# A change to a kernel

A Trainium2 kernel in raw Bass. Each change is traced through the code before it is run; then its result is given, and at the end why.

## The inputs

From the reference program:

~~~python
kernel_name = 'mk_early_fusion_d1_tok_img1024_r4_0a5bd6'
~~~

The reference program's inputs, by name, type and shape:

~~~text
x: float32 [32, 64, 256, 4]
txt: float32 [32, 128, 256]
L0_tok_Wq_w: float32 [64, 64]
L0_tok_Wq_b: float32 [64]
L0_tok_Wk_w: float32 [64, 64]
L0_tok_Wk_b: float32 [64]
L0_tok_Wv_w: float32 [64, 64]
L0_tok_Wv_b: float32 [64]
L0_tok_w_bias: float32 [256, 256]
L0_tok_out_w: float32 [256, 256]
L0_tok_out_b: float32 [256]
L0_tok_ln_g: float32 [256]
L0_tok_ln_b: float32 [256]
L0_tok_local_mask: bool [256, 256]
L0_attn_Wq: float32 [256, 256]
L0_attn_bq: float32 [256]
L0_attn_Wk: float32 [256, 256]
L0_attn_bk: float32 [256]
L0_attn_Wv: float32 [256, 256]
L0_attn_bv: float32 [256]
L0_attn_Wo: float32 [256, 256]
L0_attn_bo: float32 [256]
L0_attn_temperature: float32 []
L0_attn_landmark_idx: int32 [64]
L0_ffn_W1: float32 [256, 1024]
L0_ffn_b1: float32 [1024]
L0_ffn_A1: float32 [3, 256, 8]
L0_ffn_B1: float32 [3, 8, 1024]
L0_ffn_R1: float32 [256, 3]
L0_ffn_W2: float32 [1024, 256]
L0_ffn_b2: float32 [256]
L0_ffn_A2: float32 [3, 1024, 8]
L0_ffn_B2: float32 [3, 8, 256]
L0_ffn_R2: float32 [1024, 3]
~~~

## The kernel

This version passes the check below. Parts that the changes do not touch are left out, as marked.

~~~python
from contextlib import ExitStack
import concourse.bass as bass
import numpy as np
from concourse import mybir
ALU = mybir.AluOpType
# ... lines 6 to 11 stand in the diff
N = 32
C, L, HT = 64, 256, 4
M = C * HT
NT = 3
T = NT * P
HA, DA = 16, 16
NL = 64
R = DA + 1
F = 1024
FC = F // P
# ... lines 22 to 27 stand in the diff
REG = 1e-6
def constants(slots):
    hpc = P // slots
    chunks = HA // hpc
    p = np.arange(P)
    col = np.arange(P)
    bd = np.zeros((P, chunks // 2, P), np.float32)
# ... lines 35 to 41 left out
        self.s, self.pair, self.par = s, pair, par
class Signal:
    def __init__(self, sem, per=1):
        self.sem, self.per = sem, per
def wait(eng, signal, x, i=None, back=0):
    count = (x.s - back) * signal.per + (signal.per if i is None else i + 1)
    if isinstance(count, int) and count <= 0:
        return
    eng.wait_ge(signal.sem, count)
def wait_dma(eng, sems, x, back=0):
# ... lines 52 to 55 left out
def idle(block, *engines):
    for name in engines:
        {"tensor": block.tensor, "scalar": block.scalar, "gpsimd": block.gpsimd}[name](lambda eng: None)
def pipeline(eng, stages, peel=4):
    def turn(t, pair, u):
        for skew, step in stages:
            if isinstance(t, int) and not 0 <= t - skew < N:
                continue
            step(Sample(t - skew, pair + (u - skew) // 2, (u - skew) % 2))
    for t in range(peel):
        turn(t, t // 2, t % 2)
    with eng.Fori(peel // 2, N // 2) as pair:
        for u in range(2):
            turn(pair * 2 + u, pair, u)
    for t in range(N, N + peel - 2):
        turn(t, t // 2, t % 2)
class Ring:
    def __init__(self, order, free, banks):
        assert len(order) % NB == 0, len(order)
        self.order, self.free, self.banks = order, free, banks
        self.place = {job[:2]: n for n, job in enumerate(order)}
    def bank(self, stage, i=0):
        return self.banks[self.place[stage, i] % NB]
    def wait(self, eng, stage, i, x, waited=()):
        n = self.place[stage, i]
        own = self.order[n][2]
        turn, back = x.s + own, 0
        while True:
# ... lines 84 to 91 left out
            if before in waited and own - back - skew <= 0:
# ... lines 93 to 95 left out
def landmark_tables(nc, ins, slots, t):
    hpc = P // slots
    with ExitStack() as ctx, nc.Block() as block:
        def sb(name, shape, dt=F32):
            return ctx.enter_context(nc.sbuf_tensor(f"{name}_{slots}", shape, dt))
# ... lines 101 to 118 left out
        product = t.semaphore("tables_product")
        loads = [(t.ident[:, :], ins["ident"]), (t.bd[:, :, :], ins[f"bd{slots}"]),
# ... lines 121 to 127 left out
        def _(sy):
            for dst, src in loads:
                sy.dma_start(dst, src).then_inc(loaded, 16)
        @block.vector
        def _(ve):
# ... lines 133 to 137 left out
            ve.wait_ge(loaded, 16 * len(loads))
# ... lines 139 to 152 left out
            ve.wait_ge(product, 1)
# ... lines 154 to 161 left out
            ve.wait_ge(product, 2)
# ... lines 163 to 172 left out
        def _(pe):
            pe.wait_ge(link_sem, known["first"])
            pe.matmul(t.banks[0][0:NL, 0:1], tri[:, 1, :], first[:, :], start=True, stop=True).then_inc(product, 1)
            pe.wait_ge(link_sem, known["all"])
            pe.matmul(t.banks[2][:, 0:2], spread[:, :, :].rearrange("p h k -> p (h k)"), both[:, :],
                      start=True, stop=True)
            for c in range(NT):
                mm = pe.matmul(t.banks[1][:, c * slots:(c + 1) * slots], hot[:, c * P:(c + 1) * P],
                               pick[:, 0:slots], start=True, stop=True, skip_group_check=True)
            mm.then_inc(product, 1)
def count_tokens(nc, ins, number):
    with ExitStack() as ctx, nc.Block() as block:
        def sb(name, shape, dt=F32):
            return ctx.enter_context(nc.sbuf_tensor(name, shape, dt))
# ... lines 187 to 198 left out
        def _(sy):
            sy.dma_start(idx[:, :], ins["idx"]).then_inc(loaded, 16)
            sy.dma_start(lower[:, :, :].rearrange("a i j -> a (i j)"), ins["lower"]).then_inc(loaded, 16)
        @block.vector
        def _(ve):
# ... lines 204 to 232 left out
    link(ve.scalar_tensor_tensor(out=gap, in0=gap, scalar=0.25, in1=gap, op0=ALU.mult, op1=ALU.mult))
# ... lines 234 to 237 left out
    for _ in range(3):
        link(ve.tensor_tensor(w, y, y, ALU.mult))
        link(ve.scalar_tensor_tensor(out=w, in0=w, scalar=-0.5, in1=v, op0=ALU.mult, op1=ALU.mult))
        link(ve.scalar_tensor_tensor(out=y, in0=w, scalar=1.5, in1=y, op0=ALU.add, op1=ALU.mult))
    ve.scalar_tensor_tensor(out=neg, in0=total, scalar=-0.5, in1=y, op0=ALU.mult, op1=ALU.mult)\
        .then_inc(made.sem, 1)
def systems_phase(nc, ins, t, slots, spill):
    hpc = P // slots
    CH = HA // hpc
    CPO = CH // 2
    TL = T + slots
    TB = max(1, CH * P // 512)
    TW = CH * P // TB
    ZB = 1 if slots == SMALL else 2
    CZ = CH // ZB
    sfx = f"_{slots}"
    with ExitStack() as ctx, nc.Block() as block:
        def sb(name, shape, dt=F32):
            return ctx.enter_context(nc.sbuf_tensor("a_" + name + sfx, shape, dt))
        def sem(name):
            return t.semaphore("a_" + name)
# ... lines 259 to 270 left out
        X = sb("x", [C + 1, 2, L, HT])
# ... lines 272 to 279 left out
        XN = sb("xn", [P, 2, NT, M])
        XT = sb("xt", [P, 2, TL])
        KT, KS = sb("kt", [P, 2, TL]), sb("ks", [P, 2, TL])
        QT, QS = sb("qt", [P, 2, T]), sb("qs", [P, 2, T])
        VA = sb("va", [P, 2, NT, HA, R])
        LL, LS = sb("ll", [P, CH, P]), sb("ls", [P, CH, P])
# ... lines 286 to 291 left out
        Z = sb("z", [P, 2, CH, R])
        W = sb("w", [P, 2, CH, slots])
        order = ([("kv", 0, 0), ("kv", 1, 0), ("q", 0, 0)] + [("t", i, 2) for i in range(NT * TB)]
# ... lines 295 to 299 left out
        ready = {s: Signal(sem("ready_" + s), n) for s, n in per.items()}
        free = {s: Signal(sem("free_" + s), n) for s, n in per.items()}
        ring = Ring(order, free, t.banks)
        weights = sem("weights")
        mask_ready = sem("mask_ready")
        ew_ready = sem("ew_ready")
        ones_set = sem("ones_set")
# ... lines 307 to 330 left out
        loads = [(wkv[:, :], ins["wkv"]), (wq[:, :], ins["wq_tok"]), (res[:, :, :], ins["res"]),
                 (ow[:, :, :], ins["ow"]), (ew[:, :, :], ins["w_bias"]), (mask8[:, :, :], ins["mask"]),
                 (ln_g[:, :], ins["ln_g"].broadcast_to([P, M])), (ln_b[:, :], ins["ln_b"].broadcast_to([P, M])),
                 (bv[:, :], ins["bv"].broadcast_to([P, M])), (ba["q"][:, :], ins["bq"]), (ba["k"][:, :], ins["bk"])]
# ... lines 335 to 369 left out
        def _(pe):
            def kv(i):
                def step(x):
                    wait_dma(pe, x_loaded, x)
                    ring.wait(pe, "kv", i, x)
                    o = ring.bank("kv", i)[:, :].rearrange("p (a n) -> p a n", a=2)
                    for h in range(HT):
                        mm = pe.matmul(o[:, :, h * C:(h + 1) * C], X[:, x.par, i * P:(i + 1) * P, h],
                                       wkv[:, :].rearrange("p (a n) -> p a n", a=2), start=True, stop=True,
                                       skip_group_check=True)
                    mm.then_inc(ready["kv"].sem, 1)
                return step
            def q(i):
                def step(x):
                    ring.wait(pe, "q", i, x)
                    for h in range(HT):
                        mm = pe.matmul(ring.bank("q")[(h % 2) * C:(h % 2 + 1) * C, (h // 2) * L:(h // 2 + 1) * L],
                                       wq[:, :], X[:, x.par, :, h], start=True, stop=True, skip_group_check=True)
                    mm.then_inc(ready["q"].sem, 1)
                return step
            def mix(stage, which):
                def step(x):
                    wait(pe, free["kv"] if which else ek_made, x)
                    ring.wait(pe, stage, 0, x)
                    for hp in range(2):
                        for sc in range(2):
                            mm = pe.matmul(ring.bank(stage)[:, hp * L:(hp + 1) * L],
                                           EK[:, x.par, sc, which, hp * P:(hp + 1) * P], ew[:, sc, :],
                                           start=(sc == 0), stop=(sc == 1), skip_group_check=True)
                    mm.then_inc(ready[stage].sem, 1)
# ... lines 400 to 414 left out
            def xt(i):
                def step(x):
                    wait(pe, xn_made, x)
                    ring.wait(pe, "xt", i, x)
                    o = ring.bank("xt", i)
                    for c in range(NT):
                        pe.transpose(o[:, c * P:(c + 1) * P], XN[:, x.par, c, i * P:(i + 1) * P], t.ident[:, :])
                    for c in range(NT):
                        mm = pe.matmul(o[:, T:T + P], XN[:, x.par, c, i * P:(i + 1) * P], t.gather[:, c, :],
                                       start=(c == 0), stop=(c == NT - 1), skip_group_check=True)
                    mm.then_inc(ready["xt"].sem, 1)
                return step
            def project(stage, i):
                w, width = (wa["k"], TL) if stage == "ak" else (wa["q"], T)
                def step(x):
                    wait(pe, free["xt"], x)
                    ring.wait(pe, stage, i, x, ("xt",))
                    for kc in range(2):
                        mm = pe.matmul(ring.bank(stage, i)[:, 0:width], w[:, kc, i * P:(i + 1) * P],
                                       XT[:, kc, 0:width], start=(kc == 0), stop=(kc == 1))
                    mm.then_inc(ready[stage].sem, 1)
                return step
            def v(i):
                def step(x):
                    ring.wait(pe, "v", i, x)
                    for kc in range(2):
                        mm = pe.matmul(ring.bank("v", i)[:, 0:M], XT[:, kc, i * P:(i + 1) * P], wa["v"][:, kc, :],
                                       start=(kc == 0), stop=(kc == 1))
                    mm.then_inc(ready["v"].sem, 1)
                return step
            def ln(i):
                def step(x):
                    wait(pe, ls_made, x)
                    ring.wait(pe, "ln", i, x)
                    for c in range(CH):
                        mm = pe.matmul(ring.bank("ln")[:, c:c + 1], LS[:, c, :], t.ones[:, :], start=True,
                                       stop=True, skip_group_check=True)
                    mm.then_inc(ready["ln"].sem, 1)
                return step
            def distance(stage, i):
                src, sq, width, made = (KT, KS, TL, "ak") if stage == "ck" else (QT, QS, T, "aq")
                def step(x):
                    wait(pe, free[made], x)
                    wait(pe, ll_made, x)
                    ring.wait(pe, stage, i, x, (made,))
                    o = ring.bank(stage, i)[:, 0:width]
                    pe.matmul(o, LL[:, i, :], src[:, i // CPO, 0:width], start=True, stop=False)
                    pe.matmul(o, t.bd[:, i % CPO, :], sq[:, i // CPO, 0:width], start=False, stop=True)\
                        .then_inc(ready[stage].sem, 1)
                return step
            def turned(i):
                c, b = i // TB, i % TB
                def step(x):
                    wait(pe, pk_made, x)
                    ring.wait(pe, "t", i, x)
                    for n in range(TW // P):
                        mm = pe.transpose(ring.bank("t", i)[:, n * P:(n + 1) * P],
                                          PK[:, x.par, b * (TW // P) + n, c * P:(c + 1) * P], t.ident[:, :])
                    mm.then_inc(ready["t"].sem, 1)
                return step
            def z(i):
                def step(x):
# ... lines 477 to 479 left out
                    for n in range(CZ):
                        c = i * CZ + n
                        for k in range(NT):
                            mm = pe.matmul(ring.bank("z", i)[:, n * hpc * R:(n + 1) * hpc * R],
# ... lines 484 to 496 left out
        def _(act):
# ... lines 498 to 523 left out
            def take_xt(x):
                for i in range(2):
                    wait(act, ready["xt"], x, i)
                    wait(act, ready["v"], x, back=1)
                    act.activation(XT[:, i, :], ring.bank("xt", i)[:, 0:TL], ACT.Copy).then_inc(free["xt"].sem, 1)
# ... lines 529 to 548 left out
            def take_ln(x):
                wait(act, ready["ln"], x)
                wait(act, free["cq"], x, back=1)
                act.activation(LN[:, :], ring.bank("ln")[:, 0:CH], ACT.Copy).then_inc(free["ln"].sem, 1)
# ... lines 553 to 567 left out
        def _(po):
            po.memset(VA[:, :, :, :, DA:R], 1.0).then_inc(ones_set, 1)
            po.wait_ge(weights, 16 * len(loads))
            def affine(x):
                wait(po, free["h"], x)
                wait(po, xn_made, x, back=2)
                wait_dma(po, h_stored, x, back=2)
                po.tensor_tensor(H[:, x.par, 0:2, :], H0[:, :, :], ln_g[:, :].unsqueeze(1).broadcast_to([P, 2, M]),
                                 ALU.mult).then_inc(hg_made.sem, 1)
                wait(po, hg_made, x)
                wait_dma(po, txt_loaded, x)
                po.tensor_tensor(H[:, x.par, 0:2, :], H[:, x.par, 0:2, :],
                                 ln_b[:, :].unsqueeze(1).broadcast_to([P, 2, M]), ALU.add).then_inc(h_made.sem, 1)
            def system(x):
                wait(po, pk_made, x)
                wait_dma(po, w_stored, x, back=2)
# ... lines 584 to 586 left out
                wait(po, w0_made, x)
                po.tensor_tensor(W[:, x.par, :, :], W[:, x.par, :, :],
                                 t.regd[:, :].unsqueeze(1).broadcast_to([P, CH, slots]), ALU.add).then_inc(w_made.sem, 1)
            pipeline(po, [(0, affine), (1, system)])
        @block.vector
        def _(ve):
            ve.wait_ge(weights, 16 * len(loads))
            ve.tensor_copy(maskf[:, :, :], mask8[:, :, :].bitcast(U8)).then_inc(mask_ready, 1)
            ve.wait_ge(mask_ready, 1)
            ve.tensor_tensor(maskf[:, :, :], maskf[:, :, :], ew[:, :, :], ALU.mult).then_inc(mask_ready, 1)
            ve.wait_ge(ones_set, 1)
            def v_exp_k(x):
                for i in range(2):
                    wait(ve, ek_made, x, i)
                    wait(ve, ready["num"], x, back=2)
                    ve.tensor_tensor(EK[:, x.par, i, 1, :], EK[:, x.par, i, 0, :], ring.bank("kv", i)[:, M:2 * M],
                                     ALU.mult).then_inc(free["kv"].sem, 1)
            def y(x):
# ... lines 605 to 607 left out
                ve.scalar_tensor_tensor(out=DE[:, :, :], in0=EQ[:, x.par, :, :], scalar=1.0,
                                        in1=ring.bank("den")[:, :].rearrange("p (a l) -> p a l", a=2),
                                        op0=ALU.add, op1=ALU.mult).then_inc(free["den"].sem, 1)
# ... lines 611 to 632 left out
            def landmarks(x):
# ... lines 634 to 636 left out
                for i in range(CH):
                    ve.scalar_tensor_tensor(
# ... lines 639 to 641 left out
                        op0=ALU.mult, op1=ALU.mult).then_inc(ll_made.sem, 1)
# ... lines 643 to 669 left out
            def right_sides(x):
                for i in range(ZB):
# ... lines 672 to 676 left out
                    ve.tensor_tensor(ZM[:, :, :, :],
                                     ring.bank("z", i)[:, 0:CZ * hpc * R].rearrange("p (c h r) -> p c h r", c=CZ, h=hpc),
                                     t.bz[:, :, :].unsqueeze(1).broadcast_to([P, CZ, hpc, R]), ALU.mult)\
# ... lines 680 to 682 left out
                    own = Z[:, x.par, i * CZ:(i + 1) * CZ, :]
                    ve.tensor_reduce(own, ZM[:, :, :, :].rearrange("p c h r -> p c r h"), AX_X, ALU.add)\
                        .then_inc(zr_made.sem, 1)
                    wait(ve, zr_made, x, i)
# ... lines 687 to 693 stand in the diff
    sfx = f"_{slots}"
    with ExitStack() as ctx, nc.Block() as block:
        def sb(name, shape, dt=F32):
            return ctx.enter_context(nc.sbuf_tensor("s_" + name + sfx, shape, dt))
        def sem(name):
            return t.semaphore("s_" + name)
        A = sb("a", [P, GB, rows, slots])
# ... lines 701 to 704 left out
        PR = sb("pr", [P, GB, rows, slots]) if slots == SMALL else \
            sb("pr", [P, GB, (rows + 1) * (rows + 1) // 4])
        RD = sb("rd", [P, GB, rows])
        loaded = sem("loaded")
# ... lines 709 to 715 stand in the diff
        y_sys = spill.y.rearrange("(g p k) r -> p g (k r)", p=P, k=slots)
        @block.sync
        def _(sy):
            def batch(turn, first=False):
# ... lines 720 to 723 left out
                             w_sys[:, bass.ds(turn * GB, GB), :]).then_inc(loaded, 16)
                sy.dma_start(ZL[:, :, :, :].rearrange("p g k r -> p g (k r)"),
                             z_sys[:, bass.ds(turn * GB, GB), :]).then_inc(loaded, 16)
# ... lines 727 to 737 stand in the diff
                n = [0]
                def link(instruction):
                    n[0] += 1
# ... lines 741 to 743 left out
                link(ve.tensor_copy(A[:, :, slots:rows, :], ZL[:, :, :, :].rearrange("p g k r -> p g r k")))
# ... lines 745 to 779 left out
def output_phase(nc, ins, out, t, slots, spill):
    hpc = P // slots
    CH = HA // hpc
    sfx = f"_{slots}"
    with ExitStack() as ctx, nc.Block() as block:
        def sb(name, shape, dt=F32):
# ... lines 786 to 819 stand in the diff
        free = {s: Signal(sem("free_" + s), n) for s, n in per.items()}
        ring = Ring(order, free, t.banks)
        weights = sem("weights")
        ones_set = sem("ones_set")
# ... lines 824 to 827 left out
        yy_made = Signal(sem("yy_made"), 1)
        hb_made = Signal(sem("hb_made"), 1)
        norm_made = Signal(sem("norm_made"), 2 * NT)
# ... lines 831 to 843 stand in the diff
                sy.dma_start(dst, src).then_inc(weights, 16)
            def load(x):
                wait(sy, ready["o"], x, back=2)
                sy.dma_start(PQ[:, x.par, :, :].rearrange("p c m -> p (c m)"),
                             spill.pq[bass.ds(x.s, 1)].rearrange("n p k -> p (n k)")).then_inc(pq_loaded[x.par], 16)
                wait(sy, yy_made, x, back=2)
                sy.dma_start(YL[:, x.par, :, :],
                             spill.y[bass.ds(x.s * (HA * slots), HA * slots), :].rearrange("(q p) r -> p q r", p=P))\
                    .then_inc(y_loaded[x.par], 16)
                wait(sy, free["w"], x, back=2)
                sy.dma_start(H[:, x.par, :, :].rearrange("p c m -> p (c m)"),
                             spill.h[bass.ds(x.s, 1)].rearrange("n p k -> p (n k)")).then_inc(h_loaded[x.par], 16)
# ... lines 856 to 863 left out
        def _(pe):
            def o(i):
                def step(x):
                    wait_dma(pe, pq_loaded, x)
                    wait(pe, yy_made, x)
                    ring.wait(pe, "o", i, x)
                    for c in range(CH):
                        mm = pe.matmul(ring.bank("o", i)[:, c * hpc * R:(c + 1) * hpc * R],
                                       PQ[:, x.par, c, i * P:(i + 1) * P],
                                       YY[:, x.par, c, :, :].rearrange("p h r -> p (h r)"), start=True, stop=True,
                                       skip_group_check=True)
                    mm.then_inc(ready["o"].sem, 1)
                return step
            def turn(stage, i, src, made):
                def step(x):
                    wait(pe, made, x)
                    ring.wait(pe, stage, i, x)
                    for c in range(NT):
                        mm = pe.transpose(ring.bank(stage, i)[:, c * P:(c + 1) * P], src[:, c, i * P:(i + 1) * P],
                                          t.ident[:, :])
                    mm.then_inc(ready[stage].sem, 1)
                return step
            def w(i):
# ... lines 887 to 895 stand in the diff
                def step(x):
                    wait(pe, free["xt"], x)
                    ring.wait(pe, "r", i, x, ("xt",))
# ... lines 899 to 905 stand in the diff
            def g(n):
                stage = ("g1", "g2")[n]
                def step(x):
# ... lines 909 to 949 stand in the diff
            pipeline(pe, stages)
        @block.scalar
        def _(act):
            act.wait_ge(weights, 16 * len(loads))
            def take_g(n):
# ... lines 955 to 979 stand in the diff
                wait(act, ready["xt"], x, back=1)
                for i in range(NT):
                    act.activation(XN[:, i, :], H2[:, x.par, i, :], ACT.Identity, bias=RS[:, 1, i:i + 1],
                                   scale=RS[:, 0, i:i + 1]).then_inc(xn_made.sem, 1)
            def exp(n):
                def step(x):
                    b = gate_buffers[n]
                    wait(act, logits[n], x)
# ... lines 988 to 999 stand in the diff
                wait(po, ready["o"], x, back=2)
                po.tensor_tensor(YY[:, x.par, :, :, :], YL[:, x.par, :, :].unsqueeze(2).broadcast_to([P, CH, hpc, R]),
                                 t.bz[:, :, :].unsqueeze(1).broadcast_to([P, CH, hpc, R]), ALU.mult)\
                    .then_inc(yy_made.sem, 1)
            def add_bias(x):
                wait_dma(po, h_loaded, x)
                po.tensor_tensor(H[:, x.par, :, :], H[:, x.par, :, :], bo[:, :].unsqueeze(1).broadcast_to([P, NT, M]),
                                 ALU.add).then_inc(hb_made.sem, 1)
            pipeline(po, [(0, spread), (0, add_bias)])
# ... lines 1009 to 1015 stand in the diff
                    b = ring.bank("o", i)[:, 0:HA * R].rearrange("p (h r) -> p h r", h=HA)
                    ve.tensor_scalar(NM[:, i, :], b[:, :, DA], 1e-10, None, ALU.max).then_inc(norm_made.sem, 1)
                    wait(ve, norm_made, x, 2 * i)
                    ve.reciprocal(NR[:, i, :], NM[:, i, :]).then_inc(norm_made.sem, 1)
                    wait(ve, norm_made, x, 2 * i + 1)
                    wait(ve, ready["ot"], x, back=1)
                    ve.tensor_tensor(O[:, i, :].rearrange("p (h d) -> p h d", h=HA), b[:, :, 0:DA],
                                     NR[:, i, :].unsqueeze(2).broadcast_to([P, HA, DA]), ALU.mult)\
                        .then_inc(free["o"].sem, 1)
                return step
            def finish(x):
                for i in range(NT):
                    wait(ve, lora_added, x, i)
# ... lines 1029 to 1040 stand in the diff
                wait(ve, free["y"], x, back=2)
                for i in range(NT):
                    wait(ve, ready["w"], x, i)
                    ve.tensor_tensor(H2[:, x.par, i, :], H[:, x.par, i, :], ring.bank("w", i)[:, 0:M], ALU.add)\
# ... lines 1045 to 1051 left out
            def shift(n):
                def step(x):
                    b = gate_buffers[n]
                    wait(ve, exps[n], x, back=1)
                    if n == 0:
# ... lines 1057 to 1060 left out
                        ve.tensor_tensor(b["d"][:, :, :], p, b["mx"][:, :].unsqueeze(2).broadcast_to([P, NT, E]),
                                         ALU.subtract).then_inc(logits[n].sem, 1)
# ... lines 1063 to 1071 left out
            def gate(n):
                def step(x):
                    b = gate_buffers[n]
# ... lines 1075 to 1077 left out
                    ve.reciprocal(b["rec"][:, :], b["sum"][:, :]).then_inc(gates[n].sem, 1)
                    wait(ve, gates[n], x, 1)
                    ve.scalar_tensor_tensor(out=b["gate"][:, :, :], in0=b["e"][:, :, :], scalar=1.0 / RK,
                                            in1=b["rec"][:, :].unsqueeze(2).broadcast_to([P, NT, E]),
# ... lines 1082 to 1103 stand in the diff
class Spill:
    pass
def computation(nc, ins, out, banks, semaphore, slots):
    hpc = P // slots
    CH = HA // hpc
    with ExitStack() as ctx:
        def sb(name, shape):
            return ctx.enter_context(nc.sbuf_tensor(f"{name}_{slots}", shape, F32))
        t, spill = Tables(banks, semaphore), Spill()
        t.ident = sb("ident", [P, P])
# ... lines 1114 to 1121 left out
        spill.h = nc.dram_tensor(f"h_spill_{slots}", (N, P, NT * M), F32, kind="Internal").ap()
        spill.pq = nc.dram_tensor(f"pq_spill_{slots}", (N, P, CH * T), F32, kind="Internal").ap()
        spill.w = nc.dram_tensor(f"w_spill_{slots}", (N * HA * slots, slots), F32, kind="Internal").ap()
        spill.z = nc.dram_tensor(f"z_spill_{slots}", (N * HA * slots, R), F32, kind="Internal").ap()
# ... lines 1126 to 1132 stand in the diff
        banks = [ctx.enter_context(nc.psum_tensor(f"bank{i}", [P, 512], F32)) for i in range(NB)]
        number = ctx.enter_context(nc.sbuf_tensor("number", [1, 1], I32))
        count_tokens(nc, ins, number)
        semaphores = {}
        def semaphore(name):
            if name not in semaphores:
                semaphores[name] = ctx.enter_context(nc.semaphore(name))
            return semaphores[name]
        tokens = nc.values_load(number[0:1, 0:1], min_val=1, max_val=NL)
        with nc.If(tokens <= SMALL):
            computation(nc, ins, out, banks, semaphore, SMALL)
        with nc.Else():
            computation(nc, ins, out, banks, semaphore, NL)
def kernel(x, txt, L0_tok_Wq_w, L0_tok_Wq_b, L0_tok_Wk_w, L0_tok_Wk_b, L0_tok_Wv_w, L0_tok_Wv_b, L0_tok_w_bias,
# ... lines 1147 to 1153 left out
    def rows(w):
        w = a(w)
        return w.reshape(w.shape[0] // P, P, w.shape[1]).transpose(1, 0, 2)
    def experts(w):
        w = a(w)
        return w.transpose(1, 0, 2).reshape(w.shape[1], -1)
    one = np.ones((1, L * HT), np.float32)
    res = np.zeros((C + 1, HT, P), np.float32)
    for h in range(HT):
        own = slice(h % 2 * C, (h % 2 + 1) * C)
        res[:C, h, own], res[C, h, own] = np.eye(C), a(L0_tok_out_b)[h * C:(h + 1) * C]
    low = np.tril(np.ones((NL, NL), np.float32), -1)
    arrays = {
        "x": a(x).reshape(N, C, L * HT),
        "txt": a(txt),
        "wkv": np.concatenate([np.concatenate([a(L0_tok_Wk_w).T, a(L0_tok_Wv_w).T], 1),
                               np.concatenate([a(L0_tok_Wk_b), a(L0_tok_Wv_b)])[None]], 0),
        "wq_tok": np.concatenate([a(L0_tok_Wq_w).T, a(L0_tok_Wq_b)[None]], 0),
        "res": res,
        "ow": rows(L0_tok_out_w),
        "w_bias": rows(a(L0_tok_w_bias).T),
        "mask": rows(a(L0_tok_local_mask).T).copy().view(np.int32),
        "ln_g": a(L0_tok_ln_g)[None], "ln_b": a(L0_tok_ln_b)[None], "one_row": one,
        "wa_q": rows(a(L0_attn_Wq).T), "wa_k": rows(a(L0_attn_Wk).T), "wa_v": rows(a(L0_attn_Wv).T),
        "bq": a(L0_attn_bq).reshape(2, P).T, "bk": a(L0_attn_bk).reshape(2, P).T, "bv": a(L0_attn_bv)[None],
# ... lines 1179 to 1187 stand in the diff
    for slots in (SMALL, NL):
        arrays[f"bd{slots}"], arrays[f"bz{slots}"], arrays[f"diag{slots}"] = constants(slots)
    nc = _bacc.Bacc("TRN2", target_bir_lowering=False, num_devices=1)
    ins = {}
    feeds = {}
    for name, array in arrays.items():
        array = np.ascontiguousarray(array)
        feeds[f"in_{name}"] = array
        ins[name] = nc.dram_tensor(f"in_{name}", array.shape, mybir.dt.from_np(array.dtype), kind="ExternalInput").ap()
# ... lines 1197 to 1199 left out
~~~

## The check

Each version is built for the chip and then run in the instruction-level simulator with its race detector on. The run must end, and the outputs must be finite and agree with the reference within bounds. A version can fail by a data race, a semaphore race, a deadlock, NaN or inf, wrong values, a read of memory that it has not written, or a refusal by the build. The simulator fills memory that was never written with NaN and refuses most reads of bytes that still belong to an earlier tile.

## Change 1, to the kernel above

~~~diff
--- before.py
+++ after.py
@@ -6,6 +6,7 @@
 ACT = mybir.ActivationFunctionType
 F32 = mybir.dt.float32
 I32 = mybir.dt.int32
+FR = mybir.dt.float32r
 U8 = mybir.dt.uint8
 AX_X = mybir.AxisListType.X
 P = 128
@@ -22,6 +23,8 @@
 E, RK = 3, 8
 ER = E * RK
 GATED = ER + E
+GE = GATED + GATED % 2
+G3 = 32
 NB = 8
 SMALL = 16
 EPS = 1e-5
@@ -687,7 +690,12 @@
                     ve.tensor_scalar(own, own, t.reg[:, 1:2], None, ALU.mult).then_inc(z_made.sem, 1)
             pipeline(ve, [(0, v_exp_k), (2, take_turned), (0, y), (2, right_sides), (1, landmarks), (0, stats1),
                           (1, take_v), (1, clamp), (0, stats2)])
-def solve_phase(nc, t, slots, spill):
+def product(pe, out, operands, start, stop):
+    passes = [(a[:, u], b[:, v]) for a, b in operands for u, v in ((0, 0), (0, 1), (1, 0))]
+    for n, (a, b) in enumerate(passes):
+        mm = pe.matmul(out, a, b, start=start and n == 0, stop=stop and n == len(passes) - 1)
+    return mm
+def solve_phase(nc, ins, t, slots, spill):
     GB = N * HA // P if slots == SMALL else 1
     TURNS = N * HA // P // GB
     rows = slots + R
@@ -709,7 +717,18 @@
         moved = sem("moved")
         stored = sem("stored")
         link_sem = sem("step")
-        idle(block, "tensor", "scalar", "gpsimd")
+        idle(block, "tensor")
+        wo = sb("wo", [P, 2, M])
+        w1 = sb("w1", [P, 2, F])
+        w2 = sb("w2", [P, FC, M + GE])
+        lora_b = sb("lora_b", [3 * G3, F + M])
+        weights = sem("weights")
+        high = sem("high")
+        low_made = sem("low_made")
+        loads = [(w1[:, :, :], ins["w1"]), (w2[:, :, :], ins["w2"]), (wo[:, :, :], ins["wo"]),
+                 (lora_b[:, :], ins["lora_b"])]
+        splits = [(w1[:, :, :], t.w1[:, 0, :, :], t.w1[:, 1, :, :]), (w2[:, :, :], t.w2[:, 0, :, :], t.w2[:, 1, :, :]),
+                  (wo[:, :, :], t.wo[:, 0, :, :], t.wo[:, 1, :, :])]
         STEPS = 9 * slots - 6
         w_sys = spill.w.rearrange("(g p k) j -> p g (k j)", p=P, k=slots)
         z_sys = spill.z.rearrange("(g p k) r -> p g (k r)", p=P, k=slots)
@@ -727,11 +746,28 @@
                 sy.wait_ge(moved, turn + 1)
                 sy.dma_start(y_sys[:, bass.ds(turn * GB, GB), :],
                              YO[:, :, :, :].rearrange("p g k r -> p g (k r)")).then_inc(stored, 16)
+            for dst, src in loads:
+                sy.dma_start(dst, src).then_inc(weights, 16)
             batch(0, first=True)
             if TURNS > 1:
                 with sy.Fori(1, TURNS) as turn:
                     batch(turn)
             sy.wait_ge(stored, TURNS * 16)
+        @block.scalar
+        def _(act):
+            act.wait_ge(weights, 16 * len(loads))
+            for whole, hi, lo in splits:
+                act.activation(hi, whole, ACT.Copy).then_inc(high, 1)
+            act.activation(t.lora_b[:, :], lora_b[:, :], ACT.Copy).then_inc(high, 1)
+        @block.gpsimd
+        def _(po):
+            for n, (whole, hi, lo) in enumerate(splits):
+                po.wait_ge(high, n + 1)
+                po.tensor_tensor(lo, whole, hi, ALU.subtract).then_inc(low_made, 1)
+                po.wait_ge(low_made, n + 1)
+            po.wait_ge(high, len(splits) + 1)
+            low = slice(G3, 2 * G3)
+            po.tensor_tensor(t.lora_b[low, :], lora_b[low, :], t.lora_b[low, :], ALU.subtract)
         @block.vector
         def _(ve):
             def batch(turn):
@@ -786,34 +822,31 @@
             return ctx.enter_context(nc.sbuf_tensor("b_" + name + sfx, shape, dt))
         def sem(name):
             return t.semaphore("b_" + name)
-        wo = sb("wo", [P, 2, M])
+        wo, w1, w2, lo_b = t.wo, t.w1, t.w2, t.lora_b
         bo = sb("bo", [P, M])
-        w1 = sb("w1", [P, 2, F])
         r1 = sb("r1", [P, 2, P])
-        b1 = sb("b1", [ER + 1, F])
-        w2 = sb("w2", [P, FC, M + GATED])
-        b2 = sb("b2", [ER + 1, M])
         PQ = sb("pq", [P, 2, CH, T])
         YL = sb("yl", [P, 2, CH, R])
         YY = sb("yy", [P, 2, CH, hpc, R])
         NM = sb("nm", [P, NT, HA])
         NR = sb("nr", [P, NT, HA])
         O = sb("o", [P, NT, M])
-        OT = sb("ot", [P, 2, T])
+        OT = sb("ot", [P, 2, 2, T], FR)
         H = sb("h", [P, 2, NT, M])
         H2 = sb("h2", [P, 2, NT, M])
         ST, RS = sb("st", [P, NT, 6]), sb("rs", [P, 6, NT])
         XN = sb("xn", [P, NT, M])
-        XT = sb("xt", [P, 2, 2, T])
-        HID = sb("hid", [P, 2, FC, T])
+        XF = sb("xf", [P, 2, T])
+        XT = sb("xt", [P, 2, 2, 2, T], FR)
+        HID = sb("hid", [P, 2, 2, FC, T], FR)
         gate_buffers = [{n: sb(f"{n}{i}", shape) for n, shape in
                          (("mx", [P, NT]), ("d", [P, NT, E]), ("e", [P, NT, E]), ("sum", [P, NT]),
-                          ("rec", [P, NT]), ("gate", [P, NT, E]), ("zg", [P, NT, ER + 1]))} for i in range(2)]
-        ZT = [sb(f"zt{i}", [ER + 1, T]) for i in range(2)]
+                          ("rec", [P, NT]), ("gate", [P, NT, E]), ("zg", [P, NT, 3, G3]))} for i in range(2)]
+        ZT = [sb(f"zt{i}", [3 * G3, T], FR) for i in range(2)]
         OUT = sb("out", [P, 2, NT, M])
-        order = [("o", 0, 0), ("g2", 0, 2), ("o", 1, 0), ("o", 2, 0), ("even", 0, 1), ("odd", 0, 1),
-                 ("ot", 0, 0), ("ot", 1, 0), ("even", 1, 1), ("odd", 1, 1), ("w", 0, 0), ("w", 1, 0), ("w", 2, 0),
-                 ("even", 2, 1), ("odd", 2, 1), ("even", 3, 1), ("xt", 0, 0), ("xt", 1, 0), ("odd", 3, 1),
+        order = [("o", 0, 0), ("g2", 0, 2), ("o", 1, 0), ("o", 2, 0), ("hid", 0, 1), ("hid", 1, 1),
+                 ("ot", 0, 0), ("ot", 1, 0), ("hid", 2, 1), ("hid", 3, 1), ("w", 0, 0), ("w", 1, 0), ("w", 2, 0),
+                 ("hid", 4, 1), ("hid", 5, 1), ("hid", 6, 1), ("xt", 0, 0), ("xt", 1, 0), ("hid", 7, 1),
                  ("r", 0, 0), ("y", 0, 1), ("y", 1, 1), ("y", 2, 1), ("g1", 0, 0)]
         per = {stage: sum(1 for job in order if job[0] == stage) for stage, _, _ in order}
         ready = {s: Signal(sem("ready_" + s), n) for s, n in per.items()}
@@ -831,13 +864,17 @@
         stat = Signal(sem("stat"), NT)
         rs_made = Signal(sem("rs_made"), RSQRT_STEPS)
         xn_made = Signal(sem("xn_made"), NT)
+        ot_high = Signal(sem("ot_high"), 2)
+        xf_made = Signal(sem("xf_made"), 2)
+        xt_high = Signal(sem("xt_high"), 2)
+        hid_high = Signal(sem("hid_high"), FC)
+        zt_high = [Signal(sem(f"zt_high{i}"), 1) for i in range(2)]
         lora_added = Signal(sem("lora_added"), NT)
         logits = [Signal(sem("logits0"), 2), Signal(sem("logits1"), 2 * NT)]
         exps = [Signal(sem(f"exps{i}"), 1) for i in range(2)]
         gates = [Signal(sem(f"gates{i}"), 3) for i in range(2)]
         gated = [free["r"], Signal(sem("gated1"), NT)]
-        loads = [(wo[:, :, :], ins["wo"]), (bo[:, :], ins["bo"].broadcast_to([P, M])), (w1[:, :, :], ins["w1"]),
-                 (r1[:, :, :], ins["r1"]), (b1[:, :], ins["b1"]), (w2[:, :, :], ins["w2"]), (b2[:, :], ins["b2"])]
+        loads = [(bo[:, :], ins["bo"].broadcast_to([P, M])), (r1[:, :, :], ins["r1"])]
         @block.sync
         def _(sy):
             for dst, src in loads:
@@ -887,9 +924,8 @@
                 def step(x):
                     wait(pe, free["ot"], x)
                     ring.wait(pe, "w", i, x, ("ot",))
-                    for kc in range(2):
-                        mm = pe.matmul(ring.bank("w", i)[:, 0:M], OT[:, kc, i * P:(i + 1) * P], wo[:, kc, :],
-                                       start=(kc == 0), stop=(kc == 1))
+                    mm = product(pe, ring.bank("w", i)[:, 0:M],
+                                 [(OT[:, :, kc, i * P:(i + 1) * P], wo[:, :, kc, :]) for kc in range(2)], True, True)
                     mm.then_inc(ready["w"].sem, 1)
                 return step
             def r(i):
@@ -899,7 +935,7 @@
                     for c in range(NT):
                         for kc in range(2):
                             mm = pe.matmul(ring.bank("r")[:, c * P:(c + 1) * P],
-                                           XT[:, x.par, kc, c * P:(c + 1) * P], r1[:, kc, :],
+                                           XF[:, kc, c * P:(c + 1) * P], r1[:, kc, :],
                                            start=(kc == 0), stop=(kc == 1), skip_group_check=True)
                     mm.then_inc(ready["r"].sem, 1)
                 return step
@@ -909,41 +945,38 @@
                     wait(pe, gated[n], x)
                     ring.wait(pe, stage, 0, x)
                     for c in range(NT):
-                        mm = pe.transpose(ring.bank(stage)[0:ER + 1, c * P:(c + 1) * P],
-                                          gate_buffers[n]["zg"][:, c, :], t.ident[:, :])
+                        mm = pe.matmul(ring.bank(stage)[0:3 * G3, c * P:(c + 1) * P],
+                                       gate_buffers[n]["zg"][:, c, :, :].rearrange("p u g -> p (u g)"),
+                                       t.ident[:, :], start=True, stop=True, skip_group_check=True)
                     mm.then_inc(ready[stage].sem, 1)
                 return step
-            def hid(stage, i):
-                f = 2 * i + (stage == "odd")
+            def hid(i):
                 def step(x):
                     wait(pe, free["xt"], x)
-                    ring.wait(pe, stage, i, x, ("xt",))
-                    o = ring.bank(stage, i)[:, 0:T]
-                    for kc in range(2):
-                        pe.matmul(o, w1[:, kc, f * P:(f + 1) * P], XT[:, x.par, kc, :], start=(kc == 0), stop=False)
+                    ring.wait(pe, "hid", i, x, ("xt",))
+                    own = slice(i * P, (i + 1) * P)
+                    product(pe, ring.bank("hid", i)[:, 0:T],
+                            [(w1[:, :, kc, own], XT[:, x.par, :, kc, :]) for kc in range(2)], True, False)
                     wait(pe, free["g1"], x)
-                    pe.matmul(o, b1[:, f * P:(f + 1) * P], ZT[0][:, :], start=False, stop=True)\
-                        .then_inc(ready[stage].sem, 1)
+                    pe.matmul(ring.bank("hid", i)[:, 0:T], lo_b[:, own], ZT[0][:, :], start=False, stop=True)\
+                        .then_inc(ready["hid"].sem, 1)
                 return step
             def y(i):
                 def step(x):
-                    wait(pe, free["even"], x)
-                    wait(pe, free["odd"], x)
-                    ring.wait(pe, "y", i, x, ("odd", "even",))
-                    for f in range(FC):
-                        mm = pe.matmul(ring.bank("y", i)[:, 0:M + GATED], HID[:, x.par, f, i * P:(i + 1) * P],
-                                       w2[:, f, :], start=(f == 0), stop=(f == FC - 1))
-                    mm.then_inc(ready["y"].sem, 1)
+                    wait(pe, free["hid"], x)
+                    ring.wait(pe, "y", i, x, ("hid",))
+                    product(pe, ring.bank("y", i)[:, 0:M + GE],
+                            [(HID[:, x.par, :, f, i * P:(i + 1) * P], w2[:, :, f, :]) for f in range(FC)],
+                            True, True).then_inc(ready["y"].sem, 1)
                 return step
             def lora(x):
                 wait(pe, free["g2"], x)
                 for i in range(NT):
-                    pe.matmul(ring.bank("y", i)[:, 0:M], ZT[1][:, i * P:(i + 1) * P], b2[:, :], start=False,
+                    pe.matmul(ring.bank("y", i)[:, 0:M], ZT[1][:, i * P:(i + 1) * P], lo_b[:, F:F + M], start=False,
                               stop=True, skip_group_check=True).then_inc(lora_added.sem, 1)
             step_of = {"o": o, "ot": lambda i: turn("ot", i, O, free["o"]), "w": w,
                        "xt": lambda i: turn("xt", i, XN, xn_made), "r": r, "y": y,
-                       "g1": lambda i: g(0), "g2": lambda i: g(1),
-                       "even": lambda i: hid("even", i), "odd": lambda i: hid("odd", i)}
+                       "g1": lambda i: g(0), "g2": lambda i: g(1), "hid": hid}
             stages = [(skew, step_of[stage](i)) for stage, i, skew in order]
             stages.insert(4, (2, lora))
             pe.wait_ge(weights, 16 * len(loads))
@@ -955,25 +988,29 @@
                 def step(x):
                     stage = ("g1", "g2")[n]
                     wait(act, ready[stage], x)
-                    wait(act, (ready["odd"], lora_added)[n], x, back=1)
-                    act.activation(ZT[n][:, :], ring.bank(stage)[0:ER + 1, 0:T], ACT.Copy).then_inc(free[stage].sem, 1)
+                    wait(act, (ready["hid"], lora_added)[n], x, back=1)
+                    act.activation(ZT[n][:, :], ring.bank(stage)[0:3 * G3, 0:T], ACT.Copy).then_inc(zt_high[n].sem, 1)
                 return step
             def take_ot(x):
                 for i in range(2):
                     wait(act, ready["ot"], x, i)
                     wait(act, ready["w"], x, back=1)
-                    act.activation(OT[:, i, :], ring.bank("ot", i)[:, 0:T], ACT.Copy).then_inc(free["ot"].sem, 1)
+                    act.activation(OT[:, 0, i, :], ring.bank("ot", i)[:, 0:T], ACT.Copy).then_inc(ot_high.sem, 1)
             def take_xt(x):
                 for i in range(2):
                     wait(act, ready["xt"], x, i)
-                    wait(act, ready["odd"], x, back=2)
-                    act.activation(XT[:, x.par, i, :], ring.bank("xt", i)[:, 0:T], ACT.Copy).then_inc(free["xt"].sem, 1)
+                    wait(act, ready["hid"], x, back=2)
+                    act.activation(XT[:, x.par, 0, i, :], ring.bank("xt", i)[:, 0:T], ACT.Copy)\
+                        .then_inc(xt_high.sem, 1)
+                for i in range(2):
+                    wait(act, ready["r"], x, back=1)
+                    act.activation(XF[:, i, :], ring.bank("xt", i)[:, 0:T], ACT.Copy).then_inc(xf_made.sem, 1)
             def relu(i):
                 def step(x):
-                    wait(act, ready["even"], x, i)
+                    wait(act, ready["hid"], x, i)
                     wait(act, ready["y"], x, back=2)
-                    act.activation(HID[:, x.par, 2 * i, :], ring.bank("even", i)[:, 0:T], ACT.Relu)\
-                        .then_inc(free["even"].sem, 1)
+                    act.activation(HID[:, x.par, 0, i, :], ring.bank("hid", i)[:, 0:T], ACT.Relu)\
+                        .then_inc(hid_high.sem, 1)
                 return step
             def norm(x):
                 wait(act, rs_made, x)
@@ -988,12 +1025,14 @@
                     wait(act, gates[n], x, 2, back=1)
                     act.activation(b["e"][:, :, :], b["d"][:, :, :], ACT.Exp).then_inc(exps[n].sem, 1)
                 return step
-            pipeline(act, [(2, take_g(1)), (1, relu(0)), (0, take_ot), (1, relu(1)), (1, relu(2)), (0, norm),
-                           (1, relu(3)), (0, take_xt), (0, exp(0)), (1, exp(1)), (0, take_g(0))])
+            pipeline(act, [(2, take_g(1)), (1, relu(0)), (1, relu(1)), (0, take_ot), (1, relu(2)), (1, relu(3)),
+                           (1, relu(4)), (0, norm), (1, relu(5)), (1, relu(6)), (0, take_xt), (1, relu(7)),
+                           (0, exp(0)), (1, exp(1)), (0, take_g(0))])
         @block.gpsimd
         def _(po):
             for n in range(2):
-                po.memset(gate_buffers[n]["zg"][:, :, ER:ER + 1], 1.0).then_inc(ones_set, 1)
+                po.memset(gate_buffers[n]["zg"][:, :, :, ER + 1:G3], 0.0).then_inc(ones_set, 1)
+                po.memset(gate_buffers[n]["zg"][:, :, :, ER:ER + 1], 1.0).then_inc(ones_set, 1)
             po.wait_ge(weights, 16 * len(loads))
             def spread(x):
                 wait_dma(po, y_loaded, x)
@@ -1009,7 +1048,7 @@
         @block.vector
         def _(ve):
             ve.wait_ge(weights, 16 * len(loads))
-            ve.wait_ge(ones_set, 2)
+            ve.wait_ge(ones_set, 4)
             def divide(i):
                 def step(x):
                     wait(ve, ready["o"], x, i)
@@ -1029,12 +1068,33 @@
                     wait_dma(ve, out_stored, x, back=2)
                     ve.tensor_tensor(OUT[:, x.par, i, :], H2[:, x.par, i, :], ring.bank("y", i)[:, 0:M], ALU.add)\
                         .then_inc(free["y"].sem, 1)
-            def relu(i):
-                def step(x):
-                    wait(ve, ready["odd"], x, i)
+            def low_hid(i):
+                def step(x):
+                    wait(ve, hid_high, x, i)
                     wait(ve, ready["y"], x, back=2)
-                    ve.tensor_scalar(HID[:, x.par, 2 * i + 1, :], ring.bank("odd", i)[:, 0:T], 0.0, None, ALU.max)\
-                        .then_inc(free["odd"].sem, 1)
+                    ve.scalar_tensor_tensor(out=HID[:, x.par, 1, i, :], in0=ring.bank("hid", i)[:, 0:T], scalar=0.0,
+                                            in1=HID[:, x.par, 0, i, :], op0=ALU.max, op1=ALU.subtract)\
+                        .then_inc(free["hid"].sem, 1)
+                return step
+            def low_ot(x):
+                for i in range(2):
+                    wait(ve, ot_high, x, i)
+                    wait(ve, ready["w"], x, back=1)
+                    ve.tensor_tensor(OT[:, 1, i, :], ring.bank("ot", i)[:, 0:T], OT[:, 0, i, :], ALU.subtract)\
+                        .then_inc(free["ot"].sem, 1)
+            def low_xt(x):
+                for i in range(2):
+                    wait(ve, xf_made, x, i)
+                    wait(ve, xt_high, x, i)
+                    wait(ve, ready["hid"], x, back=2)
+                    ve.tensor_tensor(XT[:, x.par, 1, i, :], ring.bank("xt", i)[:, 0:T], XT[:, x.par, 0, i, :],
+                                     ALU.subtract).then_inc(free["xt"].sem, 1)
+            def low_zt(n):
+                def step(x):
+                    stage = ("g1", "g2")[n]
+                    wait(ve, zt_high[n], x)
+                    ve.tensor_tensor(ZT[n][2 * G3:3 * G3, :], ring.bank(stage)[2 * G3:3 * G3, 0:T],
+                                     ZT[n][2 * G3:3 * G3, :], ALU.subtract).then_inc(free[stage].sem, 1)
                 return step
             def residual(x):
                 wait(ve, hb_made, x)
@@ -1082,22 +1142,19 @@
                                             op0=ALU.mult, op1=ALU.mult).then_inc(gates[n].sem, 1)
                     wait(ve, gates[n], x, 2)
                     wait(ve, ready[("g1", "g2")[n]], x, back=1)
-                    if n == 0:
-                        p = ring.bank("r")[:, 0:NT * P].rearrange("p (c g) -> p c g", c=NT)[:, :, 0:ER]
-                        zg = ve.tensor_tensor(b["zg"][:, :, 0:ER].rearrange("p c (e r) -> p c e r", e=E),
-                                              p.rearrange("p c (e r) -> p c e r", e=E),
-                                              b["gate"][:, :, :].unsqueeze(3).broadcast_to([P, NT, E, RK]), ALU.mult)
-                        zg.then_inc(free["r"].sem, 1)
-                        return
                     for i in range(NT):
-                        zg = ve.tensor_tensor(b["zg"][:, i, 0:ER].rearrange("p (e r) -> p e r", e=E),
-                                              ring.bank("y", i)[:, M:M + ER].rearrange("p (e r) -> p e r", e=E),
-                                              b["gate"][:, i, :].unsqueeze(2).broadcast_to([P, E, RK]), ALU.mult)
-                        zg.then_inc(gated[n].sem, 1)
-                return step
-            pipeline(ve, [(0, divide(0)), (0, divide(1)), (0, divide(2)), (2, finish), (1, relu(0)), (1, relu(1)),
-                          (0, residual), (1, relu(2)), (1, relu(3)), (0, shift(0)), (0, gate(0)),
-                          (1, shift(1)), (1, gate(1))])
+                        p = ring.bank("r")[:, i * P:i * P + ER] if n == 0 else ring.bank("y", i)[:, M:M + ER]
+                        zg = ve.tensor_tensor(
+                            b["zg"][:, i, :, 0:ER].rearrange("p u (e r) -> p u e r", e=E),
+                            p.rearrange("p (e r) -> p e r", e=E).unsqueeze(1).broadcast_to([P, 3, E, RK]),
+                            b["gate"][:, i, :].unsqueeze(1).unsqueeze(3).broadcast_to([P, 3, E, RK]), ALU.mult)
+                        if n or i == NT - 1:
+                            zg.then_inc(gated[n].sem, 1)
+                return step
+            pipeline(ve, [(0, divide(0)), (2, low_zt(1)), (0, divide(1)), (0, divide(2)), (1, low_hid(0)),
+                          (1, low_hid(1)), (2, finish), (0, low_ot), (1, low_hid(2)), (1, low_hid(3)),
+                          (0, residual), (1, low_hid(4)), (1, low_hid(5)), (1, low_hid(6)), (0, low_xt),
+                          (1, low_hid(7)), (0, shift(0)), (0, gate(0)), (1, shift(1)), (1, gate(1)), (0, low_zt(0))])
 class Tables:
     def __init__(self, banks, semaphore):
         self.banks, self.semaphore = banks, semaphore
@@ -1126,7 +1183,13 @@
         spill.y = nc.dram_tensor(f"y_spill_{slots}", (N * HA * slots, R), F32, kind="Internal").ap()
         landmark_tables(nc, ins, slots, t)
         systems_phase(nc, ins, t, slots, spill)
-        solve_phase(nc, t, slots, spill)
+        def parts(name, shape):
+            return ctx.enter_context(nc.sbuf_tensor(f"{name}_{slots}", shape, FR))
+        t.wo = parts("wo", [P, 2, 2, M])
+        t.w1 = parts("w1", [P, 2, 2, F])
+        t.w2 = parts("w2", [P, 2, FC, M + GE])
+        t.lora_b = parts("lora_b", [3 * G3, F + M])
+        solve_phase(nc, ins, t, slots, spill)
         output_phase(nc, ins, out, t, slots, spill)
 def build(nc, ins, out):
     with ExitStack() as ctx:
@@ -1179,9 +1242,11 @@
         "wo": rows(a(L0_attn_Wo).T), "bo": a(L0_attn_bo)[None],
         "temperature": a(L0_attn_temperature).reshape(1, 1), "idx": a(L0_attn_landmark_idx).reshape(1, NL),
         "w1": rows(L0_ffn_W1), "r1": rows(np.concatenate([experts(L0_ffn_A1), a(L0_ffn_R1), np.zeros((M, P - GATED), np.float32)], 1)),
-        "b1": np.concatenate([a(L0_ffn_B1).reshape(ER, F), a(L0_ffn_b1)[None]], 0),
-        "w2": rows(np.concatenate([a(L0_ffn_W2), experts(L0_ffn_A2), a(L0_ffn_R2)], 1)),
-        "b2": np.concatenate([a(L0_ffn_B2).reshape(ER, M), a(L0_ffn_b2)[None]], 0),
+        "w2": rows(np.concatenate([a(L0_ffn_W2), experts(L0_ffn_A2), a(L0_ffn_R2),
+                                   np.zeros((F, GE - GATED), np.float32)], 1)),
+        "lora_b": np.tile(np.concatenate([np.concatenate([a(L0_ffn_B1).reshape(ER, F), a(L0_ffn_B2).reshape(ER, M)], 1),
+                                          np.concatenate([a(L0_ffn_b1), a(L0_ffn_b2)])[None],
+                                          np.zeros((G3 - ER - 1, F + M), np.float32)], 0), (3, 1)),
         "ident": np.eye(P, dtype=np.float32), "tri": np.stack([low, low.T], 1),
         "iota": np.arange(T, dtype=np.float32)[None], "lower": low.reshape(1, NL * NL),
     }
~~~

### Trace

1. Hunks in diff order.
 - Constants: `FR`, `GE = 28` (GATED = 27), `G3 = 32`.
 - `product`: three matmul passes per operand pair.
 - `solve_phase`: takes `ins`; staging tiles wo, w1, w2, lora_b; semaphores weights, high, low_made; Scalar makes high parts, GpSimd low parts.
 - `output_phase` buffers: FR pairs for OT, XT, HID; XF; `zg` [P,3,3,32]; ZT [96,384]. Stages `even`/`odd` become `hid` 0..7 in `order`.
 - Signals: ot_high, xf_made, xt_high, hid_high, zt_high. Loads shrink to bo and r1.
 - PE: `w`, `hid`, `y` use `product`; `r` reads XF; `g` is a matmul with the identity; `lora` uses lo_b.
 - Scalar: high parts, eight relus, new stage list.
 - GpSimd: four memsets. Vector: `low_*` steps, per-chunk gate, new stage list.
 - `computation`: four FR tables. Host arrays: w2 padded, lora_b tiled.

2. Shapes. Host w2 is 256 + 24 + 3 + 1 = 284 = M + GE columns, split to [P,8,284]. lora_b has 24 + 1 + 7 = 32 rows, tiled to 96, with 1024 + 256 columns. Both match their tiles. A y output is 284 fp32 = 1136 bytes, inside a 2 KiB bank; hid is 384 fp32 = 1536 bytes.

3. Staging in `solve_phase`. Sync issues four DMAs on `weights`; Scalar waits 64, the full total, so partial counts cannot mislead it. `high` rises 1..4, and GpSimd waits n + 1 before each subtraction. The last subtraction waits 4, then rewrites rows 32..63 of `t.lora_b`. It carries no increment, so the next phase depends on the Block's end, whose code is not printed. The product of 96 rows is hi·hi + hi·lo(B) + lo·hi(B): ZT rows 32..63 are high and rows 64..95 low. The algebra closes.

4. Space, slots = 64, output phase per partition. The largest are HID 49152, PQ 24576, XT 12288; with the rest about 131 KB. Tables add 16384 + 18176 + 4096 + 5120 = 43776 bytes. About 175 KB plus small tables stays well under the roughly 208 KiB that the Trainium skill's SBUF page gives for trn2.

5. Is `zg` fully written before PE reads it? Columns 25..31 get 0, column 24 gets 1, and Vector waits `ones_set` 4; columns 0..23 are written for all three copies by `gate`. For n = 0 only the third chunk increments `free["r"]`; the Vector queue is strict FIFO and the third instruction follows the other two. No fault is shown there.

6. Bank places, with `place % NB` and 24 jobs:
 - 0: o0, hid2, xt0
 - 1: g2, hid3, xt1
 - 2: o1, w0, hid7
 - 3: o2, w1, r
 - 4: hid0, w2, y0
 - 5: hid1, hid4, y1
 - 6: ot0, hid5, y2
 - 7: ot1, hid6, g1
 
 Thus hid0 of turn t reuses the bank of y0 from turn t-1, and hid1 the bank of y1. These jobs have skew 1: in turn 2, hid0 handles sample 1, while the bank still holds y0 of sample 0. `lora` at `stages.insert(4, (2, lora))` adds into y0..y2 of sample 0 just before hid0, so those banks are live until `finish` reads them.

7. Who releases y? Only `finish`: `ring.bank("y", i)[:, 0:M], ALU.add)` followed by `.then_inc(free["y"].sem, 1)`. Its skew is 2, so sample 0 is finished in turn 2. `ring.wait(pe, "hid", i, x, ("xt",))` has only `xt` in its waited tuple, so y is not exempt. Part of `Ring.wait` is left out, but the reuse requires a wait for free y ≥ 1; omitting it would overwrite an unread bank.

8. Where does `finish` now stand on Vector? The old list was `(0, divide(2)), (2, finish), (1, relu(0))`: finish came before any hid consumer. The new list is `(1, low_hid(0)), (1, low_hid(1)), (2, finish)`. Could the hid consumers complete before finish?
 
 Turn 0: samples with t - skew < 0 are skipped, so no hid or finish. Turn 1: hid0 handles sample 0; no earlier y occupies bank 4; relu(0) gives hid_high 1 and low_hid(0) runs. All eight hid jobs complete, then y0..y2 of sample 0.
 
 Turn 2, Vector: divide(0), low_zt(1), divide(1), divide(2), then low_hid(0) for sample 1. `wait(ve, hid_high, x, i)` needs 1·8 + 0 + 1 = 9; the value is 8.
 
 Turn 2, Scalar: take_g(1), then relu(0) for sample 1 needs ready hid ≥ 9; the value is 8.
 
 Turn 2, PE: o0, g2, o1, o2, lora, then hid0 for sample 1 needs free y ≥ 1; the value is 0.
 
 The increment of free y belongs to `finish(0)`, behind low_hid(0) on Vector. The circle is PE hid0 → finish → (Vector order) low_hid(0) → hid_high 9 → relu(0) → ready hid 9 → PE hid0.

9. Can anything break the circle? `finish` waits `lora_added`, which PE can supply: lora waits free g2, which low_zt(1) gives after `zt_high[1]`; low_zt(1) stands before low_hid(0). So PE gets through lora, yet Vector cannot skip past low_hid(0) to use it. No other printed instruction raises free y or hid_high. Turn 2 is in the peeled part of `pipeline`, so it is reached on every run.

10. Remaining places. take_xt waits ready r back=1 before XF is rewritten, and low_xt waits both xf_made and xt_high before freeing the xt bank, so Scalar's two reads of that bank are over. low_ot follows ot_high and its low part waits ready w back=1. HID low writes wait ready y back=2, matching its two parities. The ZT rewrite waits ready hid or lora_added back=1. None of these fails earlier.

11. Weighing. Build acceptance of float32r operands and mixed input types is the remaining uncertainty; pairs given to each matmul are both FR, and counts are even. The certain fault is the cycle at turn 2 of the output phase, for either slots value and any schedule. Forecast: the kernel hangs, with PE on free y, Scalar on ready hid and Vector on hid_high.

Verdict before the run: it deadlocks (chance of passing: 4 in 100).

### Result

The version deadlocked.

~~~text
DeadlockException: Deadlock detected!
simulate(): machine quiescent with 26 timeline(s) still parked — deadlock:
  core 0 I-3091: parked on SemWait { wait: SyncWait { sync_type: semaphore, id: 190, ant_name: Some("b_free_y"), wait_mode: sem_ge_imm, wait_value: Some(3), wait_reg: None }, receive_overhead_ns: 0 }
  core 0 I-3488: parked on SemWait { wait: SyncWait { sync_type: semaphore, id: 190, ant_name: Some("b_free_y"), wait_mode: sem_ge_imm, wait_value: Some(1), wait_reg: None }, receive_overhead_ns: 29 }
  core 0 I-4752: parked on SemWait { wait: SyncWait { sync_type: semaphore, id: 176, ant_name: Some("b_ready_hid"), wait_mode: sem_ge_imm, wait_value: Some(9), wait_reg: None }, receive_overhead_ns: 8 }
[cut]
~~~

## Trying a fix

Step 8 found this circle. `b_free_y` ≥ 1 (I-3488) is PE's `hid0`, and `b_ready_hid` ≥ 9 (I-4752) is Scalar's `relu(0)`; `b_free_y` ≥ 3 (I-3091) is likely the output store. The message is cut. `finish` must precede `low_hid(0)`.

~~~diff
--- before.py
+++ after.py
@@ -1152,6 +1152,6 @@
                             zg.then_inc(gated[n].sem, 1)
                 return step
-            pipeline(ve, [(0, divide(0)), (2, low_zt(1)), (0, divide(1)), (0, divide(2)), (1, low_hid(0)),
-                          (1, low_hid(1)), (2, finish), (0, low_ot), (1, low_hid(2)), (1, low_hid(3)),
+            pipeline(ve, [(0, divide(0)), (2, low_zt(1)), (0, divide(1)), (0, divide(2)), (2, finish), (1, low_hid(0)),
+                          (1, low_hid(1)), (0, low_ot), (1, low_hid(2)), (1, low_hid(3)),
                           (0, residual), (1, low_hid(4)), (1, low_hid(5)), (1, low_hid(6)), (0, low_xt),
                           (1, low_hid(7)), (0, shift(0)), (0, gate(0)), (1, shift(1)), (1, gate(1)), (0, low_zt(0))])
~~~

`finish` needs `lora_added`, which PE supplies before `hid0` once `low_zt(1)`, still ahead of it, raises free g2. Then free y reaches 3 and `hid0`, `hid1` and `ot0` get their banks. Following the other stages through a turn shows no second circle. No count or space changes. The remaining risk is a race or rounding fault in later turns that the hang hid, such as the uncounted first two `zg` writes for n = 0. Chance of passing: 85 in 100.

The patched version passed the check.

The run confirms that the circle was the stage order on Vector, and that no race or rounding fault was hidden behind it for the check to find; the patched version was not run on a chip. The patch cures the fault. It restores the old place of `finish` ahead of the hid consumers and keeps the split operands and all eight `hid` jobs. The printed part of the message does not show Vector's wait on `hid_high`; that moving `finish` alone ends the hang bears that link out.

## Why change 1 failed

The deciding rule is in the code: waits held in program order must not form a circle. The kernel before the change kept `(2, finish)` ahead of `(1, relu(0))`, so the old sample's banks were released before any wait on the newer hid job. A chip would hang too: the Trainium skill's TensorE page calls VectorE's queue strict FIFO, and the semaphore counts are the same.

The trace in hindsight. The forecast was right, and by the real cause. Step 8 decided it, with the bank map of step 6 and the ownership of `free["y"]` in step 7. One remark in step 11 is too wide: the operands are both FR in `product` and in the `lo_b` matmuls, while `o`, `r` and `g` multiply F32 by F32. No pair is mixed, so the forecast does not change. Recounted: the bank map, 284 columns, 43776 bytes of tables and the threshold 1·8 + 0 + 1 = 9 all hold.

Step 7 rested on the left-out part of `Ring.wait`; the parked wait on `b_free_y` ≥ 1 bears it out. Step 3 leaned on the unprinted end of the Block. The first run already settles step 11's doubt about the build, since the program was simulated, and the patched version shows that the check accepts the float32r operands and the staging.

To carry over. When a change adds or reorders stages in per-engine pipelines that share a ring of PSUM banks, check for each reused bank that the instruction releasing the older job stands, on its own engine, before any wait that depends on the newer job in that bank, and itself waits for nothing that depends on the newer job.
